# A change to a kernel

A Trainium2 kernel in raw Bass. Each change is traced through the code before it is run; then its result is given, and at the end why.

## The inputs

From the reference program:

~~~python
kernel_name = 'mk_gnn_resnorm_d4_gnn_r16_e3bad9'
~~~

The reference program's inputs, by name, type and shape:

~~~text
x: float32 [3125, 256]
src: int32 [100000]
dst: int32 [100000]
edge_type_8: int32 [100000]
edge_weight: float32 [100000]
edge_weight_n2: float32 [100000]
L0_gnn_gamma: float32 [256]
L0_gnn_beta: float32 [256]
L0_gnn_W_in: float32 [256, 256]
L0_gnn_b_in: float32 [256]
L0_gnn_W_out: float32 [256, 256]
L0_gnn_b_out: float32 [256]
L0_gnn_W_x2i: float32 [512, 512]
L0_gnn_b_x2i: float32 [512]
L0_gnn_W_h2h: float32 [256, 512]
L1_gnn_basis: float32 [4, 256, 256]
L1_gnn_w_comp: float32 [8, 4]
L1_gnn_bias: float32 [256]
L2_gnn_W: float32 [256, 256]
L2_gnn_b_lin: float32 [256]
L2_gnn_att: float32 [4, 128]
L2_gnn_b_conv: float32 [256]
L3_gnn_weight: float32 [8, 256, 256]
L3_gnn_bias: float32 [256]
~~~

## The kernel

This version passes the check below. Parts that the changes do not touch are left out, as marked.

~~~python
from contextlib import ExitStack
import numpy as np
import concourse.bass as bass
from concourse import mybir
F32 = mybir.dt.float32
BF16 = mybir.dt.bfloat16
I32 = mybir.dt.int32
I16 = mybir.dt.int16
ALU = mybir.AluOpType
ACT = mybir.ActivationFunctionType
AX = mybir.AxisListType
P = 128
N = 3125
E = 100000
D = 256
R = 8
NB = 4
H = 4
DH = D // H
T = -(-N // P)
# ... lines 21 to 24 left out
GRP = 4
RING = 4
BODY = GRP * RING
EC = -(-E // (P * BODY)) * BODY
EH = EC // 2
PAIRS = -(-E // (2 * P)) + T
CH = -(-2 * PAIRS // BODY) * BODY
# ... lines 32 to 38 left out
W_ROW = D + 4
SEG = DH + 2
TRASHES = 32
SHARE = 2
ROWC = CHP + 2 * BUCKETS
FULL_PAIRS = E // (2 * P)
SRING = 6
# ... lines 46 to 48 left out
class Count:
    def __init__(self, eng, sem):
        self.eng, self.sem, self.n, self.base, self.k = eng, sem, 0, None, 0
# ... lines 52 to 59 left out
    def wait(self, but=0):
        self.eng.wait_ge(self.sem, self.value() - but)
    def enter(self, i, per):
        assert self.base is None or self.k == self.per, (self.k, self.per)
        self.base, self.k, self.per = i * per + self.n, 0, per
    def leave(self, count):
        assert self.k == self.per, (self.k, self.per)
        self.n, self.base = self.n + count * self.per, None
# ... lines 68 to 75 left out
    def sb(self, name, shape, dt=F32):
        return self.ctx.enter_context(self.nc.sbuf_tensor(f"{self.tag}_{name}", shape, dt))
    def ps(self, name, shape, dt=F32):
        return self.ctx.enter_context(self.nc.psum_tensor(f"{self.tag}_{name}", shape, dt))
    def sem(self, name):
        self.sems.append(self.nc.alloc_semaphore(f"{self.tag}_{name}"))
        return self.sems[-1]
# ... lines 83 to 111 left out
def sort_edges(nc, g, a, h_dram, rows_dram, gate_dram):
# ... lines 113 to 115 left out
    with ExitStack() as ctx:
# ... lines 117 to 172 left out
        landed = [m.sem(f"landed_{r}") for r in range(RING)]
# ... lines 174 to 179 left out
        x_in, masked, summed, squared, h_ready, h_out = (m.sem(n) for n in (
# ... lines 181 to 185 left out
        w_made = g.big[:, T * D + 16 * D:T * D + 24 * D].rearrange("p (s i) -> p s i", s=4)
# ... lines 187 to 199 left out
        steps = EC // BODY
        @block.sync
        def _(sp):
# ... lines 203 to 211 left out
            sp.dma_start(rows_at[:, 2 * FULL_PAIRS:CHP, :], hole_row[:].unsqueeze(1).broadcast_to(
# ... lines 213 to 236 left out
            for r in range(RING):
                sp.wait_ge(landed[r], 16 * GRP * steps)
# ... lines 239 to 246 left out
        def _(dve):
# ... lines 248 to 265 left out
            for n, k in enumerate((1, 0)):
# ... lines 267 to 317 left out
                if n == 0:
# ... lines 319 to 332 left out
                    nc.vector.tensor_tensor(hole_at[:], hole_start[:], hole_col[:].unsqueeze(2).broadcast_to(
# ... lines 334 to 357 left out
            dve.wait_ge(summed, 1)
# ... lines 359 to 362 left out
            dve.wait_ge(summed, 2)
# ... lines 364 to 392 left out
        def _(pe):
# ... lines 394 to 424 left out
            last.then_inc(summed, 1)
# ... lines 426 to 430 left out
            last.then_inc(summed, 1)
# ... lines 432 to 463 left out
        def _(act):
            def stage(at, r):
                s = slice(r * GRP, (r + 1) * GRP)
                nc.scalar.copy(ring_place[:, s], place[:, bass.ds(at, GRP)])
                nc.scalar.copy(ring_rec[:, s, :], rec[:, bass.ds(at, GRP), :]).then_inc(staged, 1)
            def turn_of(i):
                for r in range(RING):
                    act.wait_ge(landed[r], i * (16 * GRP))
                    stage(i * BODY + r * GRP, r)
# ... lines 473 to 475 left out
            with act.Fori(1, steps // 2) as i:
                turn_of(i)
            roots.root(act, rstd[:], var[:])
            with act.Fori(steps // 2, steps) as i:
                turn_of(i)
        @block.gpsimd
        def _(pool):
# ... lines 483 to 506 left out
            for b in range(BUCKETS):
                for j in range(2):
                    pool.indirect_dma_start(rows_dram.ap(), bass.IndirectOffsetOnAxis(ap=hole_at[:, b, j:j + 1], axis=0),
                                            hole_row[:], None).then_inc(holes_cleared, 16)
            pool.wait_ge(emptied, 16)
            with pool.Fori(0, steps) as i:
                for r in range(RING):
                    pool.wait_ge(staged, i * RING + (r + 1))
                    pool.sem_inc(tick, 1)
                    for j in range(r * GRP, (r + 1) * GRP):
                        pool.indirect_dma_start(rec_dram.ap(), bass.IndirectOffsetOnAxis(
                            ap=ring_place[:, j:j + 1], axis=0), ring_rec[:, j, :], None).then_inc(landed[r], 16)
def spread_rows(nc, g, rows_dram):
    with ExitStack() as ctx:
        m = Mem(nc, ctx, "spread")
        rows = m.sb("rows", [P, SRING * GRP, W_ROW])
# ... lines 523 to 530 left out
        landed = [m.sem(f"landed_{r}") for r in range(SRING)]
        block = ctx.enter_context(nc.Block())
        h_tiles = g.big[:, 0:(T + 1) * D].rearrange("p (t d) -> p t d", d=D)
        total = CH // GRP
        def slot(r):
            return slice(r % SRING * GRP, (r % SRING + 1) * GRP)
        def in_full(turn_of):
            for i in range(SLOOPS):
                turn_of(i, STURN)
            turn_of(SLOOPS, SLEFT)
# ... lines 541 to 543 left out
        def _(sp):
            for r in range(SRING):
                sp.wait_ge(landed[r], 16 * GRP * ((total - r + SRING - 1) // SRING))
        @block.scalar
        def _(act):
            def stage(i, r):
                if beyond(i, r):
                    return
                if not (isinstance(i, int) and i * STURN + r < SRING):
                    act.wait_ge(landed[r % SRING], i * (16 * GRP * (STURN // SRING)) + 16 * GRP * (r // SRING))
                at = i * (STURN * GRP) + r * GRP
                nc.scalar.copy(ring_place[:, slot(r)], g.rec[0][:, bass.ds(at, GRP), 7])
                nc.scalar.copy(ring_end[:, slot(r), :], g.rec[0][:, bass.ds(at, GRP), :]).then_inc(staged, 1)
# ... lines 557 to 562 left out
            def turn_of(i, count):
                for r in range(count):
                    stage(i, r + 4)
                    back_of(i, r + 1)
# ... lines 567 to 570 left out
            in_full(turn_of)
        @block.vector
        def _(dve):
            def build(i, r):
# ... lines 575 to 577 left out
                nc.vector.tensor_tensor(hot_b[:, r % 4, :, :], g.iota[:, 0:P].unsqueeze(1).broadcast_to([P, GRP, P]),
                                        ring_end[:, slot(r), 2].unsqueeze(2).broadcast_to([P, GRP, P]),
                                        ALU.is_equal).then_inc(hot_ready, 1)
            def make(i, r):
                dve.wait_ge(gathered, i * STURN + (r + 5))
                nc.vector.tensor_copy(rows[:, slot(r), D:D + 3], ring_end[:, slot(r), 4:7])
                nc.vector.tensor_tensor(rows[:, slot(r), 0:D], p_r[:, r % 3, :, :],
                                        ring_end[:, slot(r), 4].unsqueeze(2).broadcast_to([P, GRP, D]),
                                        ALU.mult).then_inc(row_made, 1)
            def turn_of(i, count):
                for r in range(count):
                    build(i, r + 3)
                    make(i, r)
            nc.vector.memset(rows[:, :, D + 3:W_ROW], 0.0)
# ... lines 592 to 594 left out
            in_full(turn_of)
        @block.tensor
        def _(pe):
# ... lines 598 to 605 left out
            def gather(i, r, tiles):
                pe.wait_ge(back, i * STURN + (r + 3))
                pe.wait_ge(row_made, i * STURN + (r + 1))
                for q in range(GRP):
                    last = nc.tensor.matmul(p_r[:, r % 3, q, :], hot_t[:, r % 4, q, :],
                                            h_tiles[:, bass.ds(tiles[q // 2], 1), :].rearrange("p t d -> p (t d)"),
                                            start=True, stop=True)
                last.then_inc(gathered, 1)
            def turn_of(i, count):
                for r in range(count):
                    n = i * STURN + r
                    turn_over(i, r + 1)
                    if n % 8 == 0:
                        tiles[:] = tiles_of(nc, mybir.EngineType.PE, g.pair_tile[0], n * 2, 16)
                    gather(i, r, tiles[n % 8 * 2:n % 8 * 2 + 2])
            tiles = []
            pe.sem_inc(gathered, 4)
            turn_over(0, 0)
            in_full(turn_of)
        @block.gpsimd
        def _(pool):
            def turn_of(i, count):
                for r in range(count):
                    pool.wait_ge(row_made, i * STURN + (r + 4))
                    for j in range(slot(r).start, slot(r).stop):
                        pool.indirect_dma_start(rows_dram.ap(), bass.IndirectOffsetOnAxis(
                            ap=ring_place[:, j:j + 1], axis=0), rows[:, j, :], None).then_inc(landed[r % SRING], 16)
            in_full(turn_of)
def both_sums(nc, g, h_dram, rows_dram):
    width = D + 1
    with ExitStack() as ctx:
        m = Mem(nc, ctx, "both")
        rows = m.sb("rows", [P, BODY, width])
        out_rows = m.sb("out_rows", [P, BODY, W_ROW])
        hot = m.sb("hot", [P, BODY, P])
        out_hot = m.sb("out_hot", [P, BODY, P])
        ring_row = m.sb("ring_row", [P, BODY], I32)
        ring_end = m.sb("ring_end", [P, BODY, 2])
        sums = m.ps("sums", [P, 4, 512])
        out_sums = m.ps("out_sums", [P, 4, 512])
        ready, staged, hot_ready, summed, psum_free, added, kept = (m.sem(n) for n in (
            "ready", "staged", "hot_ready", "summed", "psum_free", "added", "kept"))
        landed = [m.sem(f"landed_{r}") for r in range(RING)]
# ... lines 649 to 654 left out
        def _(sp):
            def stream(i, r):
                sp.dma_start(out_rows[:, slot(r), :],
                             rows_at[:, bass.ds(i * BODY + r * GRP, GRP), :]).then_inc(streamed[r % RING], 16)
            for r in range(RING):
                stream(0, r)
            for i in range(1, LOOPS):
                for r in range(RING):
                    sp.wait_ge(summed, i * RING + (r + 1 - RING))
                    sp.wait_ge(kept, i * RING + (r + 1 - RING))
                    stream(i, r)
        @block.scalar
        def _(act):
            def stage(i, r):
                at = i * BODY + r * GRP
                nc.scalar.copy(ring_row[:, slot(r)], g.rec[0][:, bass.ds(at, GRP), 0])
                nc.scalar.copy(ring_end[:, slot(r), :], g.rec[0][:, bass.ds(at, GRP), 2:4]).then_inc(staged, 1)
            def keep(i, r):
                act.wait_ge(streamed[r], i * 16 + 16)
                nc.scalar.copy(g.rec[1][:, bass.ds(i * BODY + r * GRP, GRP), :],
# ... lines 675 to 679 left out
            for i in range(1, LOOPS):
                for r in range(RING):
                    act.wait_ge(summed, i * RING + (r + 1 - RING))
# ... lines 683 to 685 left out
        def _(pool):
            nc.gpsimd.memset(rows[:, :, D:width], 1.0).then_inc(ready, 1)
            for i in range(0, LOOPS):
                for r in range(RING):
                    pool.wait_ge(staged, i * RING + (r + 1))
                    for j in range(r * GRP, (r + 1) * GRP):
                        pool.indirect_dma_start(rows[:, j, 0:D], None, h_dram.ap(), bass.IndirectOffsetOnAxis(
                            ap=ring_row[:, j:j + 1], axis=0)).then_inc(landed[r], 16)
        @block.tensor
        def _(pe):
            pe.wait_ge(ready, 1)
            for i in range(LOOPS):
                for r in range(RING):
# ... lines 699 to 704 left out
                    pe.wait_ge(landed[r], i * (16 * GRP) + 16 * GRP)
                    for q in range(GRP):
                        j = r * GRP + q
                        last = nc.tensor.matmul(sums[:, 2 * (r % 2) + q // 2, 0:width], hot[:, j, :], rows[:, j, :],
                                                start=q % 2 == 0, stop=q % 2 == 1)
                    last.then_inc(summed, 1)
        @block.vector
        def _(dve):
            def build(i, r):
# ... lines 714 to 718 left out
                nc.vector.tensor_tensor(
                    out_hot[:, slot(r), :], g.iota[:, 0:P].unsqueeze(1).broadcast_to([P, GRP, P]),
                    out_rows[:, slot(r), D + 2].unsqueeze(2).broadcast_to([P, GRP, P]),
                    ALU.is_equal).then_inc(hot_ready, 1)
            def turn_of(i, last_turn):
                tiles = [tiles_of(nc, mybir.EngineType.DVE, g.pair_tile[k], i * (BODY // 2), BODY // 2)
                         for k in range(2)]
                for r in range(RING):
                    if not (last_turn and r >= RING - 2):
                        build(i, r + 2)
                    dve.wait_ge(summed, i * RING + (r + 1))
                    for q in range(2):
                        if not (isinstance(i, int) and i + r + q == 0):
                            dve.wait_ge(added, i * (4 * RING) + (4 * r + 2 * q))
                        for k, (acc, part) in enumerate(((g.acc[:], sums), (g.acc2, out_sums))):
                            at = acc[:, bass.ds(tiles[k][2 * r + q], 1), 0:width].rearrange("p t d -> p (t d)")
                            nc.vector.tensor_tensor(at, part[:, 2 * (r % 2) + q, 0:width], at,
                                                    ALU.add).then_inc(added, 1)
                    dve.wait_ge(added, i * (4 * RING) + (4 * r + 4))
                    dve.sem_inc(psum_free, 1)
# ... lines 739 to 741 left out
            for i in range(LOOPS):
                turn_of(i, i == LOOPS - 1)
def aggregate(nc, g, tag, k, table, words, word, end, acc):
    width = words
    ring = 2 * RING if width * 2 <= 512 else RING
    body, loops = ring * GRP, CH // (ring * GRP)
    ahead = ring - 2
    with ExitStack() as ctx:
        m = Mem(nc, ctx, tag)
        rows = m.sb("rows", [P, body, width])
# ... lines 752 to 757 left out
        summed = m.sem("summed")
        psum_free = m.sem("psum_free")
        added = m.sem("added")
        landed = [m.sem(f"landed_{r}") for r in range(ring)]
        block = ctx.enter_context(nc.Block())
        @block.scalar
        def _(act):
            def stage(at, r):
                s = slice(r * GRP, (r + 1) * GRP)
                nc.scalar.copy(ring_row[:, s], g.rec[k][:, bass.ds(at, GRP), word])
                nc.scalar.copy(ring_end[:, s], g.rec[k][:, bass.ds(at, GRP), end]).then_inc(staged, 1)
            for r in range(ring):
                stage(r * GRP, r)
            for i in range(1, loops):
                for r in range(ring):
                    act.wait_ge(summed, i * ring + (r + 1 - ring))
                    stage(i * body + r * GRP, r)
        @block.gpsimd
        def _(pool):
            for i in range(0, loops):
                for r in range(ring):
                    pool.wait_ge(staged, i * ring + (r + 1))
                    for j in range(r * GRP, (r + 1) * GRP):
                        pool.indirect_dma_start(rows[:, j, 0:words], None, table, bass.IndirectOffsetOnAxis(
                            ap=ring_row[:, j:j + 1], axis=0)).then_inc(landed[r], 16)
        @block.tensor
        def _(pe):
            for i in range(loops):
                for r in range(ring):
                    pe.wait_ge(landed[r], i * (16 * GRP) + 16 * GRP)
                    pe.wait_ge(hot_ready, i * ring + (r + 1))
                    pe.wait_ge(psum_free, i * ring + (r + 1))
                    for q in range(GRP):
                        j = r * GRP + q
                        last = nc.tensor.matmul(sums[:, 2 * r + q // 2, 0:width], hot[:, j, :], rows[:, j, :],
                                                start=q % 2 == 0, stop=q % 2 == 1)
                    last.then_inc(summed, 1)
        @block.vector
        def _(dve):
            def build(i, r):
                dve.wait_ge(staged, i * ring + (r + 1))
                s = slice(r % ring * GRP, (r % ring + 1) * GRP)
                last = nc.vector.tensor_tensor(
                    hot[:, s, :], g.iota[:, 0:P].unsqueeze(1).broadcast_to([P, GRP, P]),
                    ring_end[:, s].unsqueeze(2).broadcast_to([P, GRP, P]), ALU.is_equal)
                last.then_inc(hot_ready, 1)
            def turn_of(i, last_turn):
                tiles = tiles_of(nc, mybir.EngineType.DVE, g.pair_tile[k], i * (body // 2), body // 2)
                for r in range(ring):
                    if not (last_turn and r >= ring - ahead):
                        build(i, r + ahead)
                    dve.wait_ge(summed, i * ring + (r + 1))
                    for q in range(2):
                        if not (isinstance(i, int) and i + r + q == 0):
                            dve.wait_ge(added, i * (2 * ring) + (2 * r + q))
                        at = acc[:, bass.ds(tiles[2 * r + q], 1), 0:width].rearrange("p t d -> p (t d)")
                        nc.vector.tensor_tensor(at, sums[:, 2 * r + q, 0:width], at, ALU.add).then_inc(added, 1)
                    dve.wait_ge(added, i * (2 * ring) + (2 * r + 2))
                    dve.sem_inc(psum_free, 1)
# ... lines 817 to 819 left out
            for i in range(loops):
                turn_of(i, i == loops - 1)
class Vector:
# ... lines 823 to 850 left out
    def to_one(self, scale, norm, most, tmp):
        self.recip(tmp, norm)
        self.ts(tmp, tmp, most, ALU.mult, 1.0, ALU.min)
        self.tt(scale, scale, tmp, ALU.mult)
# ... lines 855 to 865 left out
def tiles_of(nc, engine, pair_tile, first, count):
    return nc.values_load_multi_w_load_instructions(
        pair_tile[0:1, bass.ds(first, count)], engines=[engine], min_val=0, max_val=T,
# ... lines 869 to 871 left out
def over_tiles(ap):
    return ap.unsqueeze(1).broadcast_to([P, T, ap.shape[1]])
def over_features(ap, n=D):
    return ap.unsqueeze(2).broadcast_to([*ap.shape, n])
# ... lines 876 to 889 left out
def gated_update(nc, g, a, mixer, gate_dram):
    with ExitStack() as ctx:
# ... lines 892 to 924 left out
        def _(pool):
            pool.wait_ge(mixer.comp_in, 16 * (P // R))
            for s in range(2):
                nc.gpsimd.tensor_copy(mixer.mix[:, s, :].rearrange("p (j b) -> p j b", b=NB),
                                      mixer.comp[:].unsqueeze(1).broadcast_to([P, P // NB, NB])
# ... lines 930 to 966 left out
        def _(act):
# ... lines 968 to 973 left out
            for t in range(T):
# ... lines 975 to 979 left out
                nc.scalar.activation(gate[:, t % 2, 0, :], from_h[:, t % 4, 0:D], ACT.Tanh, scale=0.5)
# ... lines 981 to 1211 left out
def hyperbolic_prepare(nc, g, a, msg_dram):
    EXT = 1 + 2 * H * H
    OUT = D + EXT
    GROUPS = ((0, 4), (4, 8), (8, 12), (12, 16), (16, 20), (20, T))
    with ExitStack() as ctx:
# ... lines 1217 to 1243 left out
        Y = g.big[:, 0:T * H * SEG].rearrange("p (t q w) -> p t q w", q=H, w=SEG)
        msg = msg_dram.ap().rearrange("n (h w) -> n h w", w=SEG)
        by_dve = lambda t: t % 3 == 2
        def seg(t):
            return Y[:, t, :, 0:DH]
# ... lines 1249 to 1251 left out
        def _(sp):
# ... lines 1253 to 1258 left out
            for q in range(H):
                for i in range(2):
                    at = 1 + i * H * H + q * H
                    sp.dma_start(cols[q % 2 * DH:(q % 2 + 1) * DH, q // 2, at:at + H],
                                 a["L2_gnn_att"][:, i * DH:(i + 1) * DH].rearrange("h d -> d h"),
# ... lines 1264 to 1281 left out
            for lo, hi in GROUPS:
# ... lines 1283 to 1333 left out
        def _(act):
# ... lines 1335 to 1338 left out
            for o in range(2):
                nc.scalar.copy(b_wide[:, o, :], cols[:, o, 0:1].broadcast_to([P, P])).then_inc(w_back, 1)
# ... lines 1341 to 1374 left out
            def scale_by_a(t):
                act.wait_ge(ends, 1)
                nc.scalar.activation(seg(t), seg(t), ACT.Copy, scale=s["A"][:, t:t + 1]).then_inc(scaled, 1)
# ... lines 1378 to 1393 left out
            for t in range(T):
                if not by_dve(t):
                    nc.scalar.activation(seg(t), seg(t), ACT.Copy, scale=s["c"][:, t:t + 1]).then_inc(finished_a, 1)
        @block.vector
        def _(dve):
# ... lines 1399 to 1459 left out
            of_head = mask[:].unsqueeze(2).broadcast_to([P, T, 2, H * H])
            room = g.big[:, T * H * SEG:T * H * SEG + T * 2 * H * H]
            room4, room3 = (room.rearrange("p (t i k) -> p t i k", i=2, k=H * H), room.rearrange("p (n h) -> p n h", h=H))
            of_bias = consts[:, 1:EXT].rearrange("p (i k) -> p i k", i=2).unsqueeze(1).broadcast_to([P, T, 2, H * H])
# ... lines 1464 to 1524 left out
            nc.vector.tensor_tensor(Y[:, :, :, DH], sel[:, :, H:2 * H], over_features(S["c"], H), ALU.mult)
            c.step(nc.vector.tensor_tensor(Y[:, :, :, DH + 1], sel[:, :, 0:H], over_features(S["c"], H), ALU.mult))
# ... lines 1527 to 1531 left out
def neighbour_max(nc, g, msg_dram, kept_dram, local_dram):
    PER = GRP * 2 - 1
    tail = LAST // 16 * 16
    STRIPS = -(-CH // P)
    LEFT = CH - (STRIPS - 1) * P
    with ExitStack() as ctx:
        m = Mem(nc, ctx, "nmax")
        rows = m.sb("rows", [P, BODY, H * SEG])
        sj_of = rows[:].rearrange("p c (h w) -> p c h w", w=SEG)[:, :, :, DH]
        ring_row = m.sb("ring_row", [P, BODY], I32)
        away = m.sb("away", [P, BODY, P])
        short = m.sb("short", [P, 2, H, P])
        shared = m.sb("shared", [P, 2, H, P])
# ... lines 1545 to 1555 left out
        landed = [m.sem(f"landed_{r}") for r in range(RING)]
        stored = [m.sem(f"stored_{r}") for r in range(RING)]
        kept_at = kept_dram.ap().rearrange("(p c) w -> p c w", c=CH)
        block = ctx.enter_context(nc.Block())
        high = g.big[:, 0:(T + 1) * H * P].rearrange("p (t h n) -> p t h n", h=H, n=P)
        @block.sync
        def _(sp):
            sp.wait_ge(emptied, 1)
            for h in range(H):
                at = slice(h * SEG + DH, (h + 1) * SEG)
                sp.dma_start(g.scores[:, 0:T - 1, h, :], msg_dram.ap()[0:(T - 1) * P, at].rearrange(
                    "(t p) w -> p t w", p=P)).then_inc(scores_in, 16)
                sp.dma_start(g.scores[0:tail, T - 1, h, :], msg_dram.ap()[(T - 1) * P:(T - 1) * P + tail, at]
                             ).then_inc(scores_in, 16)
                sp.dma_start(g.scores[tail:LAST, T - 1, h, :], msg_dram.ap()[(T - 1) * P + tail:N, at]
# ... lines 1571 to 1574 left out
            sp.dma_start(local_dram.ap()[(STRIPS - 1) * P:CH, :], local_of[0:LEFT, STRIPS - 1, :]).then_inc(local_out, 16)
            for i in range(0, LOOPS):
                for r in range(RING):
                    sp.wait_ge(landed[r], i * (16 * GRP) + 16 * GRP)
                    sp.dma_start(kept_at[:, bass.ds(i * BODY + r * GRP, GRP), :],
                                 rows[:, r * GRP:(r + 1) * GRP, :]).then_inc(stored[r], 16)
# ... lines 1581 to 1584 left out
        def _(act):
            def stage(at, r):
                nc.scalar.copy(ring_row[:, r * GRP:(r + 1) * GRP],
                               g.rec[0][:, bass.ds(at, GRP), 0]).then_inc(staged, 1)
            act.wait_ge(placed, 1)
            def distance(at, r):
                for q in range(GRP):
                    last = nc.scalar.activation(away[:, r * GRP + q, :], g.iota[:, 0:P], ACT.Abs, scale=STEP,
                                                bias=minus_local[:, bass.ds(at + q, 1)])
                last.then_inc(away_ready, 1)
            def share(i, r):
                act.wait_ge(landed[r], i * (16 * GRP) + 16 * GRP)
# ... lines 1597 to 1600 left out
                for h in range(H):
                    last = nc.scalar.activation(shared[:, r % 2, h, :], away[:, q, :], ACT.Identity, scale=-1.0,
                                                bias=rows[:, q, h * SEG + DH:h * SEG + DH + 1])
                last.then_inc(shares, 1)
            def refill(i, r):
                act.wait_ge(taken, i * (RING * PER) + (r + 1 - RING) * PER)
                act.wait_ge(stored[r], i * 16)
                stage(i * BODY + r * GRP, r)
                distance(i * BODY + r * GRP, r)
            def turn_of(i, first=False, last_turn=False):
                share(i, 0)
                if not first:
                    refill(i, RING - 1)
                for r in range(1, RING):
                    share(i, r)
                    if not last_turn:
                        refill(i + 1, r - 1)
# ... lines 1618 to 1624 left out
            turn_of(0, first=True)
            for i in range(1, LOOPS - 1):
                turn_of(i)
            turn_of(LOOPS - 1, last_turn=True)
        @block.gpsimd
        def _(pool):
            for i in range(0, LOOPS):
                for r in range(RING):
                    pool.wait_ge(staged, i * RING + (r + 1))
                    for j in range(r * GRP, (r + 1) * GRP):
                        pool.indirect_dma_start(rows[:, j, :], None, msg_dram.ap(), bass.IndirectOffsetOnAxis(
                            ap=ring_row[:, j:j + 1], axis=0)).then_inc(landed[r], 16)
        @block.tensor
        def _(pe):
            for k in range(STRIPS):
                count = min(P, CH - k * P)
# ... lines 1641 to 1648 left out
        def _(dve):
            c = Count(dve, vec)
            v = Vector(nc, dve, c)
            nc.vector.memset(g.scores[:, T - 1, :, :], 0.0).then_inc(emptied, 1)
            nc.vector.tensor_scalar(minus_local[:], g.rec[0][:, :, 2], -STEP, None, ALU.mult).then_inc(placed, 1)
            v.did(nc.vector.memset(g.big[:, 0:(T + 1) * H * P], -STEP))
            t = Count(dve, taken)
            def shorten(r, q):
                t.step(nc.vector.tensor_tensor(
                    short[:, q % 2, :, :], sj_of[:, r * GRP + q, :].unsqueeze(2).broadcast_to([P, H, P]),
                    away[:, r * GRP + q, :].unsqueeze(1).broadcast_to([P, H, P]), ALU.subtract))
            def turn_of(i):
                t.enter(i, RING * PER)
                tiles = tiles_of(nc, mybir.EngineType.DVE, g.pair_tile[0], i * (BODY // 2), BODY // 2)
                for r in range(RING):
                    dve.wait_ge(away_ready, i * RING + (r + 1))
                    dve.wait_ge(landed[r], i * (16 * GRP) + 16 * GRP)
                    if not (isinstance(i, int) and i + r == 0):
                        t.wait()
                    shorten(r, 0)
                    for q in range(GRP):
                        if q < GRP - 2:
                            if q:
                                t.wait()
                            shorten(r, q + 1)
                        t.wait(1 if q < GRP - 2 else 0)
                        if q == GRP - 1:
                            dve.wait_ge(shares, i * RING + (r + 1))
                        at = high[:, bass.ds(tiles[2 * r + q // 2], 1), :, :].rearrange("p t h n -> p (t h) n")
                        t.step(nc.vector.tensor_tensor(
                            at, short[:, q % 2, :, :] if q < GRP - 1 else shared[:, r % 2, :, :], at, ALU.max))
            for i in range(LOOPS):
                turn_of(i)
            t.leave(LOOPS)
# ... lines 1683 to 1685 left out
                dve.wait_ge(turn, t + 1)
                nc.vector.tensor_reduce(best[:, t, :], p_t[:, t % 2, :, :], AX.X, ALU.max).then_inc(reduced, 1)
            dve.wait_ge(reduced, T + 2)
            si, top = g.sm[:, 0:T, 0:H], g.sm[:, 0:T, H:2 * H]
            dve.wait_ge(scores_in, 16 * 3 * H)
            v.did(nc.vector.memset(g.sm[:], 0.0))
            v.did(nc.vector.tensor_copy(si, g.si))
            v.tt(best[:], best[:], g.sj, ALU.max)
            v.tt(best[:], best[:], g.si, ALU.add)
            v.ts(tmp[:], best[:], 0.2, ALU.mult)
            v.tt(top, best[:], tmp[:], ALU.max)
            sm = g.sm[:].rearrange("p t s -> p (t s)")
            sm3 = g.sm3[:].rearrange("p t (s n) -> p (t s) n", n=3)
            v.did(nc.vector.tensor_copy(rest[:], sm))
            for n in range(3):
                v.did(nc.vector.tensor_copy(sm3[:, :, n], rest[:]))
                if n < 2:
                    v.tt(rest[:], rest[:], sm3[:, :, n], ALU.subtract)
def attend(nc, g, kept_dram, local_dram, msg_dram):
    W = D + H
    tail = LAST // 16 * 16
    PARTS = 3 * 2 * H
# ... lines 1708 to 1717 stand in the diff
        hot = m.sb("hot", [P, BODY, P])
        seen = m.sb("seen", [P, GRP, 2 * H])
        alpha = m.sb("alpha", [P, 2, GRP, H])
        sums = m.ps("sums", [P, 4, 512])
        p_s = m.ps("p_s", [P, 2, 512])
# ... lines 1723 to 1729 stand in the diff
        kept_at = kept_dram.ap().rearrange("(p c) w -> p c w", c=CH)
# ... lines 1731 to 1762 stand in the diff
                at, of = slice(h * SEG, h * SEG + DH), slice(h * DH, (h + 1) * DH)
                sp.dma_start(g.y[:, 0:T - 1, of], msg_dram.ap()[0:(T - 1) * P, at].rearrange(
                    "(t p) w -> p t w", p=P)).then_inc(own_in, 16)
# ... lines 1766 to 1774 stand in the diff
            for n in range(CH // GRP):
                pool.wait_ge(summed, n + 1)
                for q in range(GRP):
                    last = nc.gpsimd.tensor_scalar(hot[:, n % RING * GRP + q, :], g.iota[:],
                                                   g.rec[0][:, n * GRP + q, 2:3], None, ALU.is_equal)
# ... lines 1780 to 1799 stand in the diff
                pe.wait_ge(turned_ready, i * 2 + (r // RING + 1))
                for q in range(GRP):
                    at = (r % RING * GRP + q) * P
                    last = nc.tensor.matmul(p_s[:, r % 2, PARTS * q:PARTS * (q + 1)],
                                            hot_t[:, r // RING % 2, at:at + P],
                                            g.sm3[:, bass.ds(tiles[q // 2], 1), :].rearrange("p t s -> p (t s)"),
                                            start=True, stop=True)
                last.then_inc(looked, 1)
            def tiles_at(i):
                return tiles_of(nc, mybir.EngineType.PE, g.pair_tile[0], i * (TURN * GRP // 2), TURN * GRP // 2)
# ... lines 1810 to 1820 stand in the diff
                    pe.wait_ge(psum_free, n)
                    for q in range(GRP):
                        c = r % RING * GRP + q
                        last = nc.tensor.matmul(sums[:, 2 * (r % 2) + q // 2, 0:W], hot[:, c, :], weighted[:, c, :],
                                                start=q % 2 == 0, stop=q % 2 == 1)
                    last.then_inc(summed, 1)
                return tiles
# ... lines 1828 to 1833 stand in the diff
        def _(dve):
            c = Count(dve, vec)
            def build(i, u):
                dve.wait_ge(local_in[u % 2], (i + u // 2) * 16 + 16)
                nc.vector.tensor_scalar(hot_t[:, u % 2, :], local_row[:, u % 2, :], g.own[:], None,
                                        ALU.is_equal).then_inc(turned_ready, 1)
            def add(i, r, tiles):
                dve.wait_ge(summed, i * TURN + (r + 1 + RING))
                for q in range(2):
                    if not (isinstance(i, int) and i + r + q == 0):
                        dve.wait_ge(added, i * (2 * TURN) + (2 * r + q))
                    at = g.acc[:, bass.ds(tiles[q], 1), 0:W].rearrange("p t d -> p (t d)")
                    nc.vector.tensor_tensor(at, sums[:, 2 * (r % 2) + q, 0:W], at, ALU.add).then_inc(added, 1)
                dve.wait_ge(added, i * (2 * TURN) + (2 * r + 2))
# ... lines 1848 to 1855 stand in the diff
                    c.wait()
                then(nc.vector.tensor_reduce(
                    seen[:].rearrange("p q s -> p (q s)"),
                    p_s[:, r % 2, 0:PARTS * GRP].rearrange("p (s n) -> p s n", n=3), AX.X, ALU.add))
                then(nc.vector.tensor_tensor(al, head_rows[:, at:at + GRP, :, DH], seen[:, :, 0:H], ALU.add))
                then(nc.vector.scalar_tensor_tensor(al, al, 0.2, al, ALU.mult, ALU.max))
# ... lines 1862 to 1880 stand in the diff
                        add(i, r - 1, tiles[2 * r - 2:2 * r])
                    else:
                        if not first:
                            add(i - 1, TURN - 1, tiles[2 * TURN - 2:2 * TURN])
                        tiles = tiles_of(nc, mybir.EngineType.DVE, g.pair_tile[0], i * (TURN * GRP // 2),
                                         TURN * GRP // 2)
                return tiles
            nc.vector.memset(g.y[:, T - 1, :], 0.0).then_inc(emptied, 1)
# ... lines 1889 to 1898 stand in the diff
    W = D + H
    FIRST = 12
    tail = LAST // 16 * 16
    with ExitStack() as ctx:
        m = Mem(nc, ctx, "fin")
        conv_bias = m.sb("conv_bias", [P, D])
        bias = m.sb("bias", [P, D])
        own = m.sb("own", [P, T, H])
        tmp_h = m.sb("tmp_h", [P, T, H])
        total = m.sb("total", [P, T, H])
        square, norm, scale, t1 = (m.sb(n, [P, T]) for n in ("square", "norm", "scale", "t1"))
        junk = m.sb("junk", [P, 2, D])
        w = m.sb("w", [P, 2, R, D])
        turned = m.sb("turned", [P, 2, 2, P])
        table = m.sb("table", [P, 2, R, D])
        p_t = m.ps("p_t", [P, 2, 4, P])
        p_o = m.ps("p_o", [P, 4, 2, D])
        roots, ln = Roots(nc, m), NormTiles(m)
        (conv_in, bias_in, alphas, exps, vec, divided, biased, squared, norms, tanhs, loaded, normed, turn, back, product,
         low_out, high_out, refilled) = (m.sem(n) for n in (
            "conv_in", "bias_in", "alphas", "exps", "vec", "divided", "biased", "squared", "norms", "tanhs", "loaded",
# ... lines 1920 to 1925 left out
        flat = o_dram.ap().rearrange("n (q d) -> (n q) d", d=DH)
        upto = [min(((h + 1) * N) // (P * H), T - 1) if h < H - 1 else T - 1 for h in range(H)]
        @block.sync
        def _(sp):
            def store(h):
                sp.wait_ge(divided, h + 1)
                sp.dma_start(flat[h * N:h * N + (T - 1) * P, :].rearrange("(t p) d -> p t d", p=P),
                             y[:, 0:T - 1, h * DH:(h + 1) * DH]).then_inc(head_out[h], 16)
                sp.dma_start(flat[h * N + (T - 1) * P:h * N + (T - 1) * P + tail, :],
                             y[0:tail, T - 1, h * DH:(h + 1) * DH]).then_inc(head_out[h], 16)
                sp.dma_start(flat[h * N + (T - 1) * P + tail:(h + 1) * N, :],
                             y[tail:LAST, T - 1, h * DH:(h + 1) * DH]).then_inc(head_out[h], 16)
# ... lines 1938 to 1998 left out
        def _(act):
# ... lines 2000 to 2016 left out
            act.wait_ge(alphas, 1)
            nc.scalar.activation(own[:], own[:], ACT.Exp).then_inc(exps, 1)
# ... lines 2019 to 2045 left out
        def _(dve):
# ... lines 2047 to 2054 left out
            def to_tanh(lo, hi):
# ... lines 2056 to 2058 left out
                v.recip(scale[:, lo:hi], norm[:, lo:hi])
            def to_scale(k, lo, hi):
                s = (slice(None), slice(lo, hi))
                dve.wait_ge(tanhs, k)
                v.tt(scale[s], scale[s], t1[s], ALU.mult)
                v.tt(norm[s], norm[s], scale[s], ALU.mult)
                v.ts(norm[s], norm[s], 1e-15, ALU.max)
                v.to_one(scale[s], norm[s], MAXN, t1[s])
            def add_up(lo, hi):
                for t in range(lo, hi):
                    c.step(nc.vector.scalar_tensor_tensor(g.x[:, t, :], o[:, t, :], scale[:, t:t + 1], g.x[:, t, :],
# ... lines 2070 to 2117 left out
            dve.sem_inc(alphas, 1)
            nc.vector.memset(o[:, T - 1, :], 0.0)
            dve.wait_ge(exps, 1)
            v.tt(total[:], g.acc[:, 0:T, D:W], own[:], ALU.add)
            v.ts(total[:], total[:], 1e-15, ALU.max)
            v.recip(total[:], total[:])
            for h in range(H):
                cols = slice(h * DH, (h + 1) * DH)
                v.tt(y[:, :, cols], y[:, :, cols], over_features(own[:, :, h], DH), ALU.mult)
                v.tt(y[:, :, cols], y[:, :, cols], g.acc[:, 0:T, cols], ALU.add)
                v.tt(y[:, :, cols], y[:, :, cols], over_features(total[:, :, h], DH), ALU.mult)
# ... lines 2129 to 2151 left out
def build(nc, a, out):
# ... lines 2153 to 2158 left out
    msg_dram, kept_dram = dram("messages", (N, H * SEG)), dram("kept_rows", (P * CH, H * SEG))
    local_dram = nc.dram_tensor("local_of_edge", (CH, P), BF16)
    with ExitStack() as ctx:
# ... lines 2162 to 2168 left out
        g.earlier = m.sb("earlier", [P, P], BF16)
# ... lines 2170 to 2177 left out
        g.scores = m.sb("scores", [P, T, H, 2])
        g.si, g.sj = g.scores[:, :, :, 1], g.scores[:, :, :, 0]
        g.sm = m.sb("sm", [P, T + 1, 2 * H])
        g.sm3 = m.sb("sm3", [P, T + 1, 3 * 2 * H], BF16)
        g.big = m.sb("big", [P, (T + 1) * H * P])
        g.h = g.big[:, 0:T * D].rearrange("p (t d) -> p t d", d=D)
        g.acc2 = g.big[:, T * D:T * D + (T + 1) * (D + 1)].rearrange("p (t d) -> p t d", d=D + 1)
        g.y = g.h
        g.tmp = g.big[:, T * D:2 * T * D].rearrange("p (t d) -> p t d", d=D)
# ... lines 2187 to 2226 left out
~~~

## The check

Each version is built for the chip and then run in the instruction-level simulator with its race detector on. The run must end, and the outputs must be finite and agree with the reference within bounds. A version can fail by a data race, a semaphore race, a deadlock, NaN or inf, wrong values, a read of memory that it has not written, or a refusal by the build. The simulator fills memory that was never written with NaN and refuses most reads of bytes that still belong to an earlier tile. The race detector takes semaphore waits and drains, with what follows from them, as order. Queue order serves between TensorE's matmuls and transposes, except in the row-tile case below; on another engine it does not order a compute instruction's write after an earlier compute instruction's read, whatever the distance. It also counts as data races, when nothing orders them, two engines on one PSUM bank and 32-partition quadrant, reads included; two matmuls from different row tiles of one tiling mode into one bank and quadrant; and two Pool instructions in which different Q7 cores both read or both write the same 16 partitions, the cores being counted from each operand's start partition. A wait on an engine's compute instruction covers its earlier compute instructions. Most reads of SBUF or PSUM bytes last written under another tensor's name are refused, padding included.

## Change 1, to the kernel above

~~~diff
--- before.py
+++ after.py
@@ -1708,10 +1708,12 @@
     TURN = 2 * RING
     TURNS = CH // GRP // TURN
     WIDE = RING * GRP
+    GROUPS = CH // GRP
+    FETCHED = 6
     with ExitStack() as ctx:
         m = Mem(nc, ctx, "att")
-        rows = m.sb("rows", [P, BODY, H * SEG])
-        head_rows = rows[:].rearrange("p c (h w) -> p c h w", w=SEG)
+        rows = g.big[:, T * D:T * D + FETCHED * GRP * H * SEG].rearrange("p (c w) -> p c w", w=H * SEG)
+        head_rows = rows.rearrange("p c (h w) -> p c h w", w=SEG)
         weighted = m.sb("weighted", [P, BODY, W])
         local_row = m.sb("local_row", [P, 2, WIDE * P], BF16)
         hot_t = m.sb("hot_t", [P, 2, WIDE * P], BF16)
@@ -1723,7 +1725,7 @@
         (shared, hot_ready, turned_ready, looked, alphas, exps, ready, summed, added, vec, psum_free) = (
             m.sem(n) for n in ("shared", "hot_ready", "turned_ready", "looked", "alphas", "exps", "ready",
                                "summed", "added", "vec", "psum_free"))
-        landed = [m.sem(f"landed_{r}") for r in range(RING)]
+        landed = [m.sem(f"landed_{r}") for r in range(FETCHED)]
         local_in = [m.sem(f"local_in_{u}") for u in range(2)]
         own_in, emptied = m.sem("own_in"), m.sem("emptied")
         block = ctx.enter_context(nc.Block())
@@ -1731,32 +1733,32 @@
         local_at = local_dram.ap().rearrange("c e -> (c e)")
         @block.sync
         def _(sp):
-            def stream(i, r):
-                sp.dma_start(rows[:, r % RING * GRP:(r % RING + 1) * GRP, :],
-                             kept_at[:, bass.ds(i * (TURN * GRP) + r * GRP, GRP), :]).then_inc(landed[r % RING], 16)
+            def stream(n):
+                s = n % FETCHED * GRP
+                sp.dma_start(rows[:, s:s + GRP, :], kept_at[:, n * GRP:(n + 1) * GRP, :]
+                             ).then_inc(landed[n % FETCHED], 16)
+            def next_rows(n):
+                if n + FETCHED < GROUPS:
+                    sp.wait_ge(ready, n + 1)
+                    sp.wait_ge(shared, n + 1)
+                    stream(n + FETCHED)
             def stream_locals(i, u):
                 sp.dma_start(local_row[:, u % 2, :], local_at[bass.ds(i * (2 * WIDE * P) + u * (WIDE * P), WIDE * P)]
                              .partition_broadcast(P)).then_inc(local_in[u % 2], 16)
+            def turn_of(i):
+                for r in range(TURN):
+                    u = i * 2 + r // RING + 2
+                    if r % RING == 0 and u < 2 * TURNS:
+                        sp.wait_ge(turned_ready, u - 1)
+                        stream_locals(0, u)
+                    next_rows(i * TURN + r)
             stream_locals(0, 0)
-            for r in range(RING):
-                stream(0, r)
+            stream(0)
+            stream(1)
             stream_locals(0, 1)
-            for r in range(RING, TURN):
-                if r == RING:
-                    sp.wait_ge(turned_ready, 1)
-                    stream_locals(0, 2)
-                sp.wait_ge(ready, r + 1 - RING)
-                sp.wait_ge(shared, r + 1 - RING)
-                stream(0, r)
-            def turn_of(i, last=False):
-                for r in range(TURN):
-                    if r % RING == 0 and not (last and r == RING):
-                        sp.wait_ge(turned_ready, i * 2 + r // RING)
-                        stream_locals(i, r // RING + 1)
-                    sp.wait_ge(ready, i * TURN + (r + 1 - RING))
-                    sp.wait_ge(shared, i * TURN + (r + 1 - RING))
-                    stream(i, r)
-            for i in range(1, TURNS // 2):
+            for n in range(2, FETCHED):
+                stream(n)
+            for i in range(TURNS // 2):
                 turn_of(i)
             sp.wait_ge(emptied, 1)
             for h in range(H):
@@ -1766,9 +1768,8 @@
                 sp.dma_start(g.y[0:tail, T - 1, of], msg_dram.ap()[(T - 1) * P:(T - 1) * P + tail, at]
                              ).then_inc(own_in, 16)
                 sp.dma_start(g.y[tail:LAST, T - 1, of], msg_dram.ap()[(T - 1) * P + tail:N, at]).then_inc(own_in, 16)
-            for i in range(TURNS // 2, TURNS - 1):
+            for i in range(TURNS // 2, TURNS):
                 turn_of(i)
-            turn_of(TURNS - 1, last=True)
             sp.wait_ge(own_in, 16 * 3 * H)
         @block.gpsimd
         def _(pool):
@@ -1780,20 +1781,23 @@
                 last.then_inc(hot_ready, 1)
         @block.scalar
         def _(act):
-            for i in range(TURNS):
-                for r in range(TURN):
-                    at = r % RING * GRP
-                    act.wait_ge(alphas, i * TURN + (r + 1))
-                    act.wait_ge(summed, i * TURN + (r + 1))
-                    nc.scalar.activation(weighted[:, at:at + GRP, D:W], alpha[:, r % 2, :, :],
-                                         ACT.Exp).then_inc(exps, 1)
-                    act.wait_ge(exps, i * TURN + (r + 1))
-                    for q in range(at + GRP - SHARE, at + GRP):
-                        for h in range(H):
-                            last_one = nc.scalar.activation(weighted[:, q, h * DH:(h + 1) * DH],
-                                                            head_rows[:, q, h, 0:DH], ACT.Copy,
-                                                            scale=weighted[:, q, D + h:D + h + 1])
-                    last_one.then_inc(shared, 1)
+            def expose(n):
+                at = n % RING * GRP
+                act.wait_ge(alphas, n + 1)
+                act.wait_ge(summed, n + 1)
+                nc.scalar.activation(weighted[:, at:at + GRP, D:W], alpha[:, n % 2, :, :], ACT.Exp).then_inc(exps, 1)
+            expose(0)
+            for n in range(GROUPS):
+                if n + 1 < GROUPS:
+                    expose(n + 1)
+                act.wait_ge(exps, n + 1)
+                for q in range(GRP - SHARE, GRP):
+                    to, at = n % RING * GRP + q, n % FETCHED * GRP + q
+                    for h in range(H):
+                        last_one = nc.scalar.activation(weighted[:, to, h * DH:(h + 1) * DH],
+                                                        head_rows[:, at, h, 0:DH], ACT.Copy,
+                                                        scale=weighted[:, to, D + h:D + h + 1])
+                last_one.then_inc(shared, 1)
         @block.tensor
         def _(pe):
             def look(i, r, tiles):
@@ -1810,11 +1814,12 @@
             def turn_of(i, tiles, last_turn=False):
                 for r in range(TURN):
                     n = i * TURN + (r + 1)
-                    if r < TURN - 1:
-                        look(i, r + 1, tiles[2 * r + 2:2 * r + 4])
+                    if r < TURN - 2:
+                        look(i, r + 2, tiles[2 * r + 4:2 * r + 6])
                     elif not last_turn:
-                        tiles = tiles_at(i + 1)
-                        look(i, r + 1, tiles[0:2])
+                        if r == TURN - 2:
+                            tiles = tiles_at(i + 1)
+                        look(i, r + 2, tiles[2 * (r + 2 - TURN):2 * (r + 3 - TURN)])
                     pe.wait_ge(hot_ready, n)
                     pe.wait_ge(ready, n)
                     pe.wait_ge(shared, n)
@@ -1828,6 +1833,7 @@
             pe.sem_inc(summed, RING)
             tiles = tiles_at(0)
             look(0, 0, tiles[0:2])
+            look(0, 1, tiles[2:4])
             for i in range(TURNS):
                 tiles = turn_of(i, tiles, i == TURNS - 1)
         @block.vector
@@ -1848,8 +1854,9 @@
                 dve.sem_inc(psum_free, 1)
             def scores(i, r):
                 al = alpha[:, r % 2, :, :]
-                at = r % RING * GRP
-                dve.wait_ge(landed[r % RING], i * (16 * TURN // RING) + 16 * (r // RING + 1))
+                n = i * TURN + r
+                at = n % FETCHED * GRP
+                dve.wait_ge(landed[n % FETCHED], 16 * (n // FETCHED + 1))
                 dve.wait_ge(looked, i * TURN + (r + 1))
                 def then(ins):
                     c.step(ins)
@@ -1862,19 +1869,18 @@
                 then(nc.vector.tensor_tensor(al, al, seen[:, :, H:2 * H], ALU.subtract))
                 dve.sem_inc(alphas, 1)
             def turn_of(i, tiles, first=False, last_turn=False):
-                if not last_turn:
-                    c.enter(i, TURN * 4)
                 for r in range(TURN):
-                    at = r % RING * GRP
-                    dve.wait_ge(exps, i * TURN + (r + 1))
-                    for q in range(at, at + GRP - SHARE):
+                    n = i * TURN + r
+                    dve.wait_ge(exps, n + 1)
+                    for q in range(GRP - SHARE):
+                        to, at = n % RING * GRP + q, n % FETCHED * GRP + q
                         last = nc.vector.tensor_tensor(
-                            weighted[:, q, 0:D].rearrange("p (h d) -> p h d", h=H),
-                            head_rows[:, q, :, 0:DH],
-                            weighted[:, q, D:W].unsqueeze(2).broadcast_to([P, H, DH]), ALU.mult)
+                            weighted[:, to, 0:D].rearrange("p (h d) -> p h d", h=H),
+                            head_rows[:, at, :, 0:DH],
+                            weighted[:, to, D:W].unsqueeze(2).broadcast_to([P, H, DH]), ALU.mult)
                     last.then_inc(ready, 1)
-                    if not (last_turn and r == TURN - 1):
-                        scores(i, r + 1)
+                    if not (last_turn and r >= TURN - 2):
+                        scores(i, r + 2)
                     if r % RING == 0 and not (last_turn and r == RING):
                         build(i, r // RING + 1)
                     if r:
@@ -1889,10 +1895,10 @@
             dve.sem_inc(psum_free, 2)
             build(0, 0)
             scores(0, 0)
+            scores(0, 1)
             tiles = turn_of(0, None, first=True)
             for i in range(1, TURNS - 1):
                 tiles = turn_of(i, tiles)
-            c.leave(TURNS - 1)
             tiles = turn_of(TURNS - 1, tiles, last_turn=True)
             add(TURNS - 1, TURN - 1, tiles[2 * TURN - 2:2 * TURN])
 def finish_and_tables(nc, g, a, o_dram, t_dram, bias_ap):
~~~

### Trace

1. The diff, hunk by hunk.
 - Buffers: `rows` moves from its own SBUF tensor into `g.big` from column T*D, with 6 slots of GRP rows. `FETCHED` = 6 and `GROUPS` = CH // GRP are new.
 - `landed` goes from 4 semaphores to 6.
 - sync: `stream(n)` and `next_rows(n)` replace `stream(i, r)`. `stream_locals` now uses a global u.
 - scalar: `expose(n + 1)` (Exp into `weighted[..., D:W]`) runs ahead of group n's copies.
 - tensor: `look` runs two groups ahead instead of one, over the two `p_s` banks. `look(0, 1)` joins the prologue.
 - vector, `scores`: slot n % FETCHED, with the wait on `landed[n % FETCHED]`.
 - vector, `turn_of`: separate indices for `weighted` and rows, `scores(i, r + 2)`, and `c.enter` and `c.leave` dropped. `scores(0, 1)` joins the prologue.

2. Sizes. T = 25. PAIRS = 391 + 25 = 416, so CH = 832, GROUPS = 208, TURN = 8 and TURNS = 26. `g.big` has 26*4*128 = 13312 columns. The new rows start at 6400 and take 6*4*264 = 6336, ending at 12736, which fits. `g.y` is columns 0 to 6399, so `emptied`'s memset and the `own_in` DMAs do not touch the rows. The bytes carry the name of `g.big`, and the streams write them before they are read. SBUF use shrinks. This closes.

3. Can a row slot be refilled too early? `next_rows(n)` waits `ready` >= n+1 and `shared` >= n+1, then streams n+6 into slot n % 6. For n = 0, group 0's DVE multiplies and ScalarE copies are both complete. `scores(0)`, which also reads the slot, precedes those multiplies on DVE, so the `ready` wait covers it. The last stream is n = 201, fetching 207. Landed values: group 6 waits landed[0] >= 32, and its DMA was issued only after group 0's had landed. The two increments are ordered, so this closes.

4. Can `stream_locals` overwrite a half still being read? At i = 0, r = 0, u = 2 waits `turned_ready` >= 1, so build 0 has read half 0. At r = 4, u = 3 waits 2. The last u is 51. `build` waits `local_in[u % 2]` at 16*(u//2+1), matching the per-half count. This closes.

5. Does `expose(n + 1)` overwrite `weighted` early? It waits `summed` >= n+2. PE primes 4, so n-2 groups are summed. For n = 3 this means group 0 is done, and group 4 uses its slot 0. `alphas` >= n+2 comes from `scores(n + 1)`, issued on DVE before it waits for `exps` of group n. Group 0: both `scores(0, 0)` and `scores(0, 1)` precede the first `exps` wait, so `expose(1)` needs nothing later. No cycle appears here.

6. Does `alpha` with two slots hold `scores(n + 2)`? That call writes slot n % 2 after DVE has waited `exps` >= n+1, meaning Exp of group n has read it. This closes.

7. Does `c` still count correctly without `enter`? `base` stays None, and `n` would serve as the running value in an unrolled Python loop. The lines of `step` and `value` are left out, though the old last turn ran in this mode after `leave`. Nothing printed contradicts it.

8. `hot_t`: build u = 2 runs at DVE r = 4 after `scores(6)`, which waited `looked` >= 7. Looks 0 to 3 have therefore read hot_t[0]. Look 4 needs `turned_ready` >= 2 from the build at r = 0, and look 8 needs 3 from the build at r = 4. `scores(8)` at r = 6 comes after that. No deadlock.

9. Now `p_s`. `look` writes `p_s[:, r % 2, PARTS * q:PARTS * (q + 1)]` with `start=True`, and `scores` reads the same half with `tensor_reduce`. Each half is 512 fp32, one bank. `look` contains one wait, `pe.wait_ge(turned_ready, i * 2 + (r // RING + 1))`. What, then, orders look r+2 after the reduce of `scores(r)`?

10. Middle trip, n = 20 within the run: before look 22, PE has passed `ready` >= 20 from iteration 19, so DVE finished the multiplies of group 19. DVE issued `scores(20)` in the trip of group 18, before them. The wait covers that reduce, and bank 0 is free. At n = 1, look 3 follows `ready` >= 1. Group 0's multiplies come after `scores(0, 1)` in the prologue, so bank 1 is also free. The last look is 207 at n = 205, covered likewise.

11. First trip, r = 0. PE runs `pe.sem_inc(summed, RING)`, loads the tiles, then `look(0, 0)` into bank 0 and `look(0, 1)` into bank 1. `turn_of(0, ...)` then begins at r = 0. Since 0 < TURN - 2, it calls `look(0, 2, tiles[4:6])` before `pe.wait_ge(hot_ready, n)`, `ready`, `shared` and `psum_free`. No iteration precedes it, so the only wait passed is `turned_ready` >= 0 + (2 // 4 + 1) = 1, given by `build(0, 0)`. Its matmuls go to `p_s[:, 0, ...]`.

12. On DVE, `build(0, 0)` precedes `scores(0, 0)`, so `turned_ready` = 1 says nothing about the reduce. `scores(0, 0)` then waits landed[0] >= 16 and `looked` >= 1, and only afterwards reduces `p_s[:, 0, 0:96]`. `looked` orders look 0 before the reduce, but nothing orders the reduce before look 2. Does `tiles_at` or `psum_free` supply an edge? The tile values are loaded in the prologue, and `psum_free` is waited only after the look. No edge exists.

13. In the old order, look 1 at r = 0 went to the unused bank, and look 2 came at r = 1 behind `ready` >= 1. Moving one trip further ahead removed that edge for look 2 alone. The Trainium skill's PSUM page says that a TensorE write and a VectorE read in one bank and quadrant must be kept apart by a semaphore, because the hardware does not arbitrate. Here both touch the same bytes over all 128 partitions.

14. Weighing. The row ring, locals, `alpha` and `weighted` all hold, and no cycle of waits was found. The unordered pair is PE's look 2 writing `p_s` bank 0 and DVE's reduce for group 0 reading it. It exists on every schedule, right at the start of the attend block. Wrong scores for group 0 could also follow if PE overwrites before the read, but the race is met first. The forecast is a data race on PSUM.

Verdict before the run: it fails with a data race (chance of passing: 4 in 100).

### Result

The version failed with a data race.

~~~text
PsumBankConflict: PSUM bank conflict (core 0): DVE READ(att_p_s) and the earlier PE WRITE(att_p_s) both use PSUM bank 4, partitions 0-31, and nothing orders them: the earlier instruction is PE instruction #5319 and engine DVE is only synchronized with PE instructions through #5311.
Prior Instruction I-60935 :  PE Matmult out=[dt.float32@att_p_s_set+72:[[1024, 128], [1, 24]]] in=[dt.bfloat16@g_sm3_set:R[PE_tmp_60932][[624, 128], [1, 24]], dt.bfloat16@att_hot_t_set+1408:[[4096, 128], [1, 128]]] start_tensor_calc=True stop_tensor_calc=True tile_size=(128, 128) tile_position=(0, 0)  update:S[att_looked]++1
Current Instruction I-66918 : DVE TensorReduce wait:S[att_looked]>=1 out=[dt.float32@att_seen_set:[[32, 128], [1, 32]]] in=[dt.float32@att_p_s_set:[[1024, 128], [3, 32], [1, 3]]] op=AluOpType.add axis=AxisListType.X  update:S[att_vec]++1
~~~

## Trying a fix

Steps 11 to 13 already found this. PE matmul #5319 is the first of look 2, writing `att_p_s` bank 4; the DVE reduce of `scores(0, 0)` waits only `att_looked` >= 1, hence PE through #5311. PE needs a wait proving that reduce finished: `alphas` >= 1 before `turn_of` starts.

~~~diff
--- before.py
+++ after.py
@@ -1835,4 +1835,5 @@
             look(0, 0, tiles[0:2])
             look(0, 1, tiles[2:4])
+            pe.wait_ge(alphas, 1)
             for i in range(TURNS):
                 tiles = turn_of(i, tiles, i == TURNS - 1)
~~~

`scores(0, 0)` waits on `vec` after its instructions and only then raises `alphas`, so look 2 now follows the reduce. That group needs only look 0, `build(0, 0)` and its landed rows, all available before the new PE wait, so no cycle arises. Look 3 onward follow `ready`, which covers the reduce two groups back. Later `alphas` increments come in DVE order. The remaining risk is a second fault hidden by this early one, in the row ring or in lines left out. Chance of passing: 87 in 100.

The patched version passed the check.

The pass confirms that `alphas` >= 1 supplies the missing edge without a deadlock in the simulator; the patched version was not run on a chip. The patch cures the fault. It gives up only look 2 beside the rest of `scores(0, 0)` after its reduce. The try calls #5319 "the first of look 2", but offset `+72` is `PARTS * 3`, so it is the last, q = 3. No other printed place needs the wait.

## Why change 1 failed

The deciding rule is the one from the Trainium skill's PSUM page that step 13 cites: a semaphore must keep two engines apart on one bank and quadrant. Before change 1, look 2 came at r = 1, behind `ready` >= 1. On a chip an overlap raises `PSUM_COLLISION` and corrupts reads, and an early look 2 would replace group 0's data.

The trace in hindsight. Steps 11 and 12 decided it, and they hold. Step 7 rested on left-out lines of `Count`; the patched version's pass shows in the simulator that dropping `c.enter` and `c.leave` does no harm there. That pass likewise settles, for the checker, the row ring in `g.big`, the six `landed` semaphores and the absence of a deadlock, which steps 2 to 8 had argued. No second fault showed.

To carry over. When a producer's lookahead over two PSUM banks grows from one group to two, check the first reuse of a bank after the prologue: the wait that covers it in the steady state may come from a previous trip that does not exist yet.
